# A change to a kernel

A Trainium2 kernel in raw Bass. Each change is traced through the code before it is run; then its result is given, and at the end why.

## The inputs

The reference program's inputs, by name, type and shape:

~~~text
x: float32 [4, 512, 128]
ctx_1024: float32 [4, 32, 128]
mask_BxSxS2_bf1: bool [4, 512, 32]
mask_BxS2_bf1: bool [4, 32]
mask_BxS2_ff1: float32 [4, 32]
L0_xattn_qkv_w: float32 [384, 128]
L0_xattn_qkv_b: float32 [384]
L0_xattn_sa_out_w: float32 [128, 128]
L0_xattn_sa_out_b: float32 [128]
L0_xattn_in_proj_w: float32 [384, 128]
L0_xattn_in_proj_b: float32 [384]
L0_xattn_mha_out_w: float32 [128, 128]
L0_xattn_mha_out_b: float32 [128]
L0_xattn_lin1_w: float32 [512, 128]
L0_xattn_lin1_b: float32 [512]
L0_xattn_lin2_w: float32 [128, 512]
L0_xattn_lin2_b: float32 [128]
L0_xattn_ln1_g: float32 [128]
L0_xattn_ln1_b: float32 [128]
L0_xattn_ln2_g: float32 [128]
L0_xattn_ln2_b: float32 [128]
L0_xattn_ln3_g: float32 [128]
L0_xattn_ln3_b: float32 [128]
L0_ffn_w_switch: float32 [128, 8]
L0_ffn_b_switch: float32 [8]
L0_ffn_w1: float32 [8, 128, 512]
L0_ffn_b1: float32 [8, 512]
L0_ffn_w2: float32 [8, 512, 128]
L0_ffn_b2: float32 [8, 128]
L1_xattn_Wq: float32 [128, 128]
L1_xattn_Wkv: float32 [128, 256]
L1_xattn_Wo: float32 [128, 128]
L1_ffn_slot_query: float32 [1, 16, 128]
L1_ffn_d_Wq: float32 [128, 128]
L1_ffn_d_Wk: float32 [128, 128]
L1_ffn_d_Wv: float32 [128, 128]
L1_ffn_d_Wo: float32 [128, 128]
L1_ffn_d_bq: float32 [128]
L1_ffn_d_bk: float32 [128]
L1_ffn_d_bv: float32 [128]
L1_ffn_d_bo: float32 [128]
L1_ffn_c_Wq: float32 [128, 128]
L1_ffn_c_Wk: float32 [128, 128]
L1_ffn_c_Wv: float32 [128, 128]
L1_ffn_c_Wo: float32 [128, 128]
L1_ffn_c_bq: float32 [128]
L1_ffn_c_bk: float32 [128]
L1_ffn_c_bv: float32 [128]
L1_ffn_c_bo: float32 [128]
L1_ffn_e_ln_g: float32 [16, 128]
L1_ffn_e_ln_b: float32 [16, 128]
L1_ffn_e_W1: float32 [16, 128, 512]
L1_ffn_e_b1: float32 [16, 512]
L1_ffn_e_Wg: float32 [16, 128, 512]
L1_ffn_e_bg: float32 [16, 512]
L1_ffn_e_W2: float32 [16, 512, 128]
L1_ffn_e_b2: float32 [16, 128]
L2_xattn_Wq: float32 [64, 128]
L2_xattn_Wk: float32 [64, 128]
L2_xattn_Wv: float32 [64, 128]
L2_xattn_Wout: float32 [128, 64]
L2_ffn_w_g: float32 [128, 8]
L2_ffn_c_fc: float32 [8, 128, 512]
L2_ffn_c_proj: float32 [8, 512, 128]
L3_xattn_wq: float32 [128, 128]
L3_xattn_bq: float32 [128]
L3_xattn_wk: float32 [128, 128]
L3_xattn_bk: float32 [128]
L3_xattn_wv: float32 [128, 128]
L3_xattn_bv: float32 [128]
L3_xattn_wo: float32 [128, 128]
L3_xattn_bo: float32 [128]
L3_ffn_router_w: float32 [8, 128]
L3_ffn_w1: float32 [8, 128, 256]
L3_ffn_b1: float32 [8, 256]
L3_ffn_w2: float32 [8, 256, 128]
L3_ffn_b2: float32 [8, 128]
~~~

## The kernel

This version passes the check below. Parts that the changes do not touch are left out, as marked.

~~~python
from contextlib import ExitStack
import numpy as np
import concourse.bass as bass
from concourse import mybir
ALU = mybir.AluOpType
ACT = mybir.ActivationFunctionType
AX = mybir.AxisListType
F32 = mybir.dt.float32
BF16 = mybir.dt.bfloat16
F32R = mybir.dt.float32r
U8 = mybir.dt.uint8
U32 = mybir.dt.uint32
P = 128
B = 4
S = 512
D = 128
NK = 32
C = S // P
# ... lines 19 to 27 left out
ATT = {
# ... lines 29 to 88 left out
def turns(k, t):
    return sum(len(tiles_of(i)) for i in range(k)) + sum(i <= t for i in tiles_of(k))
# ... lines 91 to 172 left out
def build(nc, ins, out):
    ctx = ExitStack()
    with ctx:
# ... lines 176 to 180 left out
        def sem(name):
            return ctx.enter_context(nc.semaphore(name))
# ... lines 183 to 189 left out
        xT = sb("xT", [P, B, S])
# ... lines 191 to 235 left out
        KF = {n: sb("kf_" + n, [P, B, ATT[n]["R"]]) for n in ("L1", "L2")}
        VF = {"L1": sb("vf_L1", [P, B, D]), "L2": sb("vf_L2", [P, B, 2 * D])}
# ... lines 238 to 252 left out
        st = sb("st", [P, B * C, 6])
        mv = sb("mv", [P, B * C, 2])
        rstd = sb("rstd", [P, B * C])
# ... lines 256 to 260 left out
        madd_t = sb("madd_t", [P, B, C, NK])
        madd2 = sb("madd2", [P, B, NK])
# ... lines 263 to 266 left out
        lg = sb("lg", [P, B * C, E])
# ... lines 268 to 274 left out
        negmean = sb("negmean", [P, B * C])
# ... lines 276 to 318 left out
        tok_d = {"m2": nc.dram_tensor("tok2", (E * CAP2, D + 1), F32, kind="Internal").ap()}
        res_d = {"m0": nc.dram_tensor("res0", (B * S, D), F32, kind="Internal").ap(),
                 "m2": nc.dram_tensor("res2", (2 * B * S, D), F32, kind="Internal").ap()}
        ps = [ctx.enter_context(nc.psum_tensor(f"ps{i}", [P, 512], F32)) for i in range(8)]
# ... lines 323 to 346 left out
        set_up, lg_read, minus_half, res_ready = sem("set_up"), sem("lg_read"), sem("minus_half"), sem("res_ready")
        var_ready, rstd_ready = tile_sems("var_ready"), tile_sems("rstd_ready")
        tok_ready, turned, xT_ready = sem("tok_ready"), sem("turned"), sem("xT_ready")
        qR_ready = sem("qR_ready")
        proj_mm, proj_ready = sem("proj_mm"), sem("proj_ready")
        out_mm = sem("out_mm")
        kv_rep, k_mm, k_sb, v_mm, v_sb, kv_ready = (sem(n) for n in ("kv_rep", "k_mm", "k_sb", "v_mm", "v_sb", "kv_ready"))
        s_mm, s_max = tile_sems("s_mm"), tile_sems("s_max")
# ... lines 355 to 359 left out
        h_mm, h_act, y_mm, y_used = sem("h_mm"), sem("h_act"), sem("y_mm"), sem("y_used")
        lg_mm, oh_ready, cum_mm = sem("lg_mm"), sem("oh_ready"), sem("cum_mm")
        gate_e, gate_ep, gate_ready, gT_mm, gT_sb, gb_mm = (sem(n) for n in ("gate_e", "gate_ep", "gate_ready", "gT_mm", "gT_sb", "gb_mm"))
        dq_mm, qblk_ready, dv_mm, dv_sb, da_mm, att_ready = (
            sem(n) for n in ("dq_mm", "qblk_ready", "dv_mm", "dv_sb", "da_mm", "att_ready"))
        dmax, dnorm, dp_mm, dp_sb = (tile_sems(n) for n in ("dmax", "dnorm", "dp_mm", "dp_sb"))
        nm_ready, tok_act = sem("nm_ready"), sem("tok_act")
        kb_ready, kr_ready, b3_in, split = sem("kb_ready"), sem("kr_ready"), sem("b3_in"), sem("split")
        x_high, x_low, low_ready = sem("x_high"), sem("x_low"), sem("low_ready")
        x3_dve, x3_gain = sem("x3_dve"), sem("x3_gain")
        o_var, o_rstd = sem("o_var"), sem("o_rstd")
        slot_mm, slot_rows, slot_zero, e_h, e_silu, ey_use = (
            sem(n) for n in ("slot_mm", "slot_rows", "slot_zero", "e_h", "e_silu", "ey_use"))
        def W(name):
            return sq[:, slice(*SQ_AT[name])]
# ... lines 375 to 381 left out
        ident = K("ident")
        def bc(ap, shape, axes):
            for i in axes:
                ap = ap.unsqueeze(i)
            return ap.to_broadcast(shape)
        units0 = {"m0": 0, "whole": 4 * E, "m2": 4 * E + C * B}
        done0 = {"m0": 0, "whole": E, "m2": E + B}
        cols = lambda c: slice(P * c, P * c + P)
        KV = {"L0": 0, "CB": 1, "L3": 2}
        vf_t = {"L1": rep[:, :, :].rearrange("p b (c h k) -> p b c h k", c=2, h=2),
                "L2": vr[0:64, :, :].rearrange("p b (c k) -> p b c k", c=C)}
        keys_in = V("ctxT", 0, B * NK)
# ... lines 394 to 408 left out
        PLACED = {"m0": dict(cap=CAP0, eg=2, ranks=1, whole=0), "m2": dict(cap=CAP2, eg=1, ranks=2, whole=1)}
        for a in PLACED.values():
            a["nb"] = a["cap"] // P
            a["n"] = E - a["whole"]
            a["steps"] = a["cap"] // P
            a["groups"] = a["n"] // a["eg"]
# ... lines 415 to 420 stand in the diff
            return big[:, 2:4, t, :].rearrange("p g (c n) -> p g c n", c=C)[:, :, c, :]
        def moe_load(sp, name, w, F, done):
            for e in range(E):
                sp.dma_start(w[:, e, 0:F], ins[name + "w1"][e]).then_inc(done, 16)
# ... lines 425 to 436 left out
        def _(sp):
# ... lines 438 to 447 left out
            for name, a in PLACED.items():
                nb = E * a["nb"]
                if name == "m2":
# ... lines 451 to 453 left out
            sp.dma_start(mask_tok[:, :, :], ins["mask"].rearrange("b (c p) k -> p (b c) k", p=P)).then_inc(ld_s, 16)
            sp.dma_start(mask2[:, :, :], ins["mask2"].to_broadcast([P, B * NK]).rearrange("p (b k) -> p b k", b=B)).then_inc(ld_s, 16)
            sp.dma_start(mask3[:, :, :], ins["mask3"].to_broadcast([P, B * NK]).rearrange("p (b k) -> p b k", b=B)).then_inc(ld_s, 16)
# ... lines 457 to 476 left out
            def placed_traffic(name, k):
                a = PLACED[name]
                g0 = PLACED["m0"]["groups"]
                if name == "m2":
# ... lines 481 to 516 left out
        def _(pe):
# ... lines 518 to 547 left out
            def project(name):
# ... lines 549 to 552 left out
                def stage(t):
                    pe.wait_ge(xT_ready, turns(k, t))
                    mm(ps[2 * t + 1][0:width, :], w, xT[:, t, :], start=True, stop=True).then_inc(proj_mm, 1)
                return stage
            def out_tokens(name):
# ... lines 558 to 560 left out
                def stage(t):
                    if t not in tiles_of(k):
                        pe.wait_ge(tok_ready, 4 * k + t + 1)
                    else:
                        pe.wait_ge(xT_ready, turns(k, t))
# ... lines 566 to 569 left out
                    last.then_inc(out_mm, 1)
                return stage
            def up(f):
                k, blk = n["turn"] - 1, n["blk"]
                n["blk"] += 1
                def stage(t):
                    if f == 0:
                        pe.wait_ge(xT_ready, turns(k, t))
                        pe.wait_ge(ld_w2, 32)
                    if f >= 2:
                        pe.wait_ge(blk_sb[t], blk - 1)
                    mm(ps[2 * t + 1 - f % 2][:, :], W("L0l1")[:, cols(f)], xT[:, t, :], start=True, stop=True).then_inc(blk_mm[t], 1)
                return stage
            def down():
                blk = n["blk"]
                def stage(t):
                    pe.wait_ge(blk_sb[t], blk)
                    for c in range(C):
                        for f in range(4):
                            last = mm(ps[2 * t + 1][:, cols(c)], big[:, f, t, cols(c)], W("L0l2")[:, cols(f)], start=f == 0, stop=f == 3)
                    last.then_inc(out_mm, 1)
                return stage
            def score(name, u):
                a = ATT[name]
                R, H, cpu, PD = (a[i] for i in ("R", "H", "cpu", "PD"))
                proj, smax, n_att = n["proj"] - 1, n["smax"], n["att"]
                n["smax"] += 1
                def stage(t):
                    if u == 0:
                        pe.wait_ge(kr_ready, KV[name] + 1)
                        pe.wait_ge(proj_ready, 4 * proj + t + 1)
                        pe.wait_ge(qR_ready, 4 * n_att + t + 1)
                        if name == "L3":
                            pe.wait_ge(set_up, 3)
                    if u >= 2:
                        pe.wait_ge(s_max[t], smax - 1)
                    for i in range(cpu):
# ... lines 607 to 609 left out
                        last = mm(o, qR[0:PD, t, cols(u * cpu + i)], KR[name][0:PD, t, 0:R], start=name != "L3", stop=True)
                    last.then_inc(s_mm[t], 1)
                return stage
            def maxima(name):
                H, smax = ATT[name]["H"], n["smax"]
                def stage(t):
                    pe.wait_ge(s_max[t], smax)
                    for c in range(C):
                        last = nc.tensor.transpose(ps[2 * t][0:H, cols(c)], mx[:, C * t + c, 0:H], ident)
                    last.then_inc(m_turned, 1)
                n["att"] += 1
                return stage
            def prob(name, g0):
                a = ATT[name]
                RB, H, PD, m = (a[i] for i in ("RB", "H", "PD", "at_once"))
                att, blk = n["att"] - 1, n["blk"]
                n["blk"] += m
                rows = PD // a["G"]
                def stage(t):
                    if g0 == 0:
                        pe.wait_ge(mT_ready, 4 * att + t + 1)
                        pe.wait_ge(set_up, 2)
                    else:
                        pe.wait_ge(blk_sb[t], blk)
                    o = lambda g: ps[2 * t + 1 - g % 2][0:RB, :]
                    for g in range(g0, g0 + m):
                        mine = slice(rows * g, rows * (g + 1))
                        mm(o(g), KB[name][mine, t, g * RB:(g + 1) * RB], qT[mine, t, :], start=True, stop=False)
# ... lines 638 to 641 left out
            def mix(name):
                a = ATT[name]
                hb, dh = a["hb"], a["dh"]
                blk = n["blk"]
                n["mix"] += 1
                G, RB, z_at = a["G"], a["RB"], hb * dh
                group = lambda j: 32 * j // (hb * dh)
                mine = lambda j: K(name + "_of")[:, 32 * j % (hb * dh):32 * j % (hb * dh) + 32]
                def stage(t):
                    pe.wait_ge(kv_ready, KV[name] + 1)
                    pe.wait_ge(blk_sb[t], blk)
# ... lines 653 to 660 left out
                    for j in range(4):
                        last = mm(ps[2 * t + 1][32 * j:32 * j + 32, :], mine(j), big[:, group(j), t, :],
# ... lines 663 to 665 left out
                        last = mm(ps[2 * t][32 * j:32 * j + 32, :], VB[name][:, t, 32 * j:32 * j + 32], big[:, group(j), t, :],
                                  start=True, stop=True)
                    last.then_inc(av_mm, 1)
                return stage
# ... lines 670 to 681 stand in the diff
                n["after_average"] = 1
# ... lines 683 to 695 stand in the diff
                k = n["turn"] - 1
                def stage(t):
                    pe.wait_ge(xT_ready, turns(k, t))
                    for c in range(C):
                        last = mm(ps[2 * t + 1][:, c * E:(c + 1) * E], xT[:, t, cols(c)], wr[name], start=True, stop=True)
                    last.then_inc(lg_mm, 1)
                return stage
            def values():
                k = n["turn"] - 1
                def stage(t):
                    pe.wait_ge(xT_ready, turns(k, t))
                    for c in range(C):
                        last = mm(ps[2 * t][:, cols(c)], xT[:, t, cols(c)], W("Dv"), start=True, stop=True)
                    last.then_inc(dv_mm, 1)
                return stage
            def dscore(g):
                proj = n["proj"] - 1
                def stage(t):
                    if g == 0:
                        pe.wait_ge(proj_ready, 4 * proj + t + 1)
                    else:
                        pe.wait_ge(dv_sb, t + 1)
                    mm(ps[2 * t + 1 - g][:, :], qblk[:, 8 * g:8 * g + 8, :].rearrange("p h s -> p (h s)"), qT[:, t, :],
                       start=True, stop=True).then_inc(blk_mm[t], 1)
                n["blk"] += 1
                return stage
            def dturn(g):
                def stage(t):
                    pe.wait_ge(dnorm[t], g + 1)
                    for c in range(C):
                        last = nc.tensor.transpose(ps[2 * t + 1 - g][:, cols(c)], big[:, g, t, cols(c)], ident)
                    last.then_inc(dp_mm[t], 1)
                return stage
            def daverage():
                def stage(t):
                    pe.wait_ge(dp_sb[t], 2)
                    o = ps[2 * t][:, 0:2 * P]
                    for c in range(C):
                        last = mm(o, r[:, C * t + c, :], probs_T(t, c), start=c == 0, stop=c == C - 1)
                    last.then_inc(da_mm, 1)
                return stage
            def scale(where):
# ... lines 738 to 753 left out
                def stage(t):
                    pe.wait_ge(idx_ready, t + 1)
                    pe.wait_ge(named_ready, t + 1)
                    for c in range(C * t, C * t + C):
                        last = mm(ps[1][:, 0:2 * E], rank_hot[:, c, :], named[:, c, :, :].rearrange("p a b -> p (a b)"),
                                  start=c == 0, stop=c == B * C - 1)
                    if t == B - 1:
                        last.then_inc(inv_mm, 1)
                return stage
            def fuse():
                def stage(t):
                    if t == 0:
                        pe.wait_ge(ld_vo, 16)
                        pe.wait_ge(ld_c, 32)
                        mm(ps[7][:, 0:D], W("L0v"), W("L0so"), start=True, stop=True)
                        mm(ps[7][:, D:2 * D], V("L0bv").to_broadcast([P, P]), W("L0so"), start=True, stop=True).then_inc(fuse_mm, 1)
                return stage
            def keys():
                def stage(t):
                    if t == 0:
                        pe.wait_ge(ld_w, 16)
                        pe.wait_ge(fused, 2)
                        prepare("L0", keys_in)
                return stage
            def sum_fetched():
                def stage(t):
                    pe.wait_ge(back[t], 16 * 2)
                    for c in range(C):
                        for q in range(2):
                            last = mm(ps[2 * t][:, cols(c)], diagonal(B * C * q + C * t + c), yg[:, t, q, c, :], start=q == 0, stop=q == 1)
                    last.then_inc(out_mm, 1)
                return stage
            make = dict(sum=sum_fetched, turn=turn, project=project, fuse=fuse, keys=keys, out=out_tokens, up=up, down=down, score=score, maxima=maxima, prob=prob,
                        mix=mix, fscore=fscore, fsoft=fsoft, fout=fout, router=router, values=values, dscore=dscore, dturn=dturn,
# ... lines 788 to 890 left out
                        last = nc.tensor.transpose(ps[b // 4][:, cols(b % 4)], xg[:, g % 2, b * (D + 1):b * (D + 1) + D] if name == "m2" else xg0[:, g * gb + b, :], ident)
# ... lines 892 to 954 left out
                def stage(t):
                    pe.wait_ge(x_low, t + 1)
                    pe.wait_ge(lg_read, t + 1)
                    if t == 0:
                        pe.wait_ge(split, 16)
                    for f in range(2):
                        mix_product(0, t, f, ps[2 * t + f][:, :])
                    mix_units.append(n["h"])
                return stage
            make["first"] = first
            def mixture(w, F, loaded, bias):
# ... lines 966 to 985 left out
                def gates_turned():
                    pe.wait_ge(gate_ready, 1)
                    pe.wait_ge(y_used, 3)
                    nc.tensor.transpose(ps[6][:, 0:P], gate[:, :, :].rearrange("p a b -> p (a b)"), ident).then_inc(gT_mm, 1)
                def bias_rows(tiles):
                    pe.wait_ge(gT_sb, 1)
                    for t in tiles:
                        if t != 1:
                            pe.wait_ge(y_used, (4, 0, 5, 6)[t])
                        mine = slice(C * E * t, C * E * (t + 1))
# ... lines 996 to 1011 left out
            def slot_experts():
# ... lines 1013 to 1015 left out
                nc.tensor.transpose(ps[1][:, 0:P], hrow, ident).then_inc(slot_mm, 1)
# ... lines 1017 to 1032 left out
                for f in range(4):
                    last = nc.tensor.transpose(ps[6][:, cols(f)], uu[:, cols(f)], ident)
# ... lines 1035 to 1044 left out
                nc.tensor.transpose(ps[7][:, 0:P], orow[:, :], ident).then_inc(slot_mm, 1)
# ... lines 1046 to 1053 left out
            wavefront(make, SEQ2)
            placed("m2", 1, ld_m2, None, ["L3"])
            keep_busy(ps[2], BUSY_RETURN)
            wavefront(make, SEQ3)
            mixture(w3, 256, ld_m3, b2_blocks)
# ... lines 1059 to 1065 stand in the diff
                def stage(t):
                    if t not in tiles_of(k):
                        return
                    act.wait_ge(turned, turns(k, t))
                    if affine:
                        A(xT[:, t, :], ps[2 * t][:, :], ACT.Identity, bias=V("b" + affine), scale=V("g" + affine)).then_inc(xT_ready, 1)
                    elif src == "soft":
                        A(big[:, 0, t, 256:256 + P * width], ps[2 * t][:, 0:P * width], ACT.Identity).then_inc(xT_ready, 1)
                    else:
                        A(xT[:, t, :], ps[2 * t][:, :], ACT.Identity).then_inc(xT_ready, 1)
                        if k == LAST_TURN:
                            A(qTR[:, t, :], ps[2 * t][:, :], ACT.Identity).then_inc(x_high, 1)
                return stage
            def project(name):
                k = n["proj"]
                n["proj"] += 1
                bias = {"L0q": "L0bq", "Dk": "Dbk", "CBq": "CBbq", "L3q": "L3bq"}.get(name)
                def stage(t):
                    act.wait_ge(proj_mm, 4 * k + t + 1)
                    A(qT[:, t, :], ps[2 * t + 1][:, :], ACT.Identity, bias=V(bias) if bias else 0.0).then_inc(proj_ready, 1)
                    if name in ("L0q", "CBq", "L3q"):
                        A(qR[:, t, :], ps[2 * t + 1][:, :], ACT.Identity,
                          bias=V(bias) if bias else 0.0).then_inc(qR_ready, 1)
                return stage
            def prob(name, g0):
                a = ATT[name]
                RB, m = a["RB"], a["at_once"]
                blk = n["blk"]
                n["blk"] += m
                def stage(t):
                    if name == "L3":
                        act.wait_ge(set_up, 3)
                    bias = m3c[:, t:t + 1] if name == "L3" else 0.0
                    for g in range(g0, g0 + m):
                        act.wait_ge(blk_mm[t], blk + g - g0 + 1)
                        A(big[0:RB, g, t, :], ps[2 * t + 1 - g % 2][0:RB, :], ACT.Exp, bias=bias, scale=a["scale"]).then_inc(blk_sb[t], 1)
                return stage
            def fsoft(name):
                smax, f = n["smax"], n["soft"]
                n["soft"] += 1
                def stage(t):
                    act.wait_ge(s_max[t], smax)
                    A(soft(name, t), soft(name, t), ACT.Exp, scale=ATT[name]["scale"]).then_inc(f_exp, 1)
                return stage
            def counted(name, u=None):
                n["smax"] += 1
            def up(f):
                blk = n["blk"]
                n["blk"] += 1
                def stage(t):
                    act.wait_ge(blk_mm[t], blk + 1)
                    A(big[:, f, t, :], ps[2 * t + 1 - f % 2][:, :], ACT.Relu, bias=V("L0bl1", f)).then_inc(blk_sb[t], 1)
                return stage
            def dscore(g):
                blk = n["blk"]
                n["blk"] += 1
                def stage(t):
                    act.wait_ge(dmax[t], g + 1)
                    A(big[:, g, t, :], ps[2 * t + 1 - g][:, :], ACT.Exp, bias=dm[:, t, g:g + 1],
                      scale=ATT["CB"]["scale"], accum_out=dsum[:, t, g:g + 1]).then_inc(blk_sb[t], 1)
                return stage
            def dturn(g):
                def stage(t):
                    act.wait_ge(dp_mm[t], g + 1)
                    A(big[:, 2 + g, t, :], ps[2 * t + 1 - g][:, :], ACT.Identity).then_inc(dp_sb[t], 1)
# ... lines 1131 to 1146 stand in the diff
                a = ATT[name]
                act.wait_ge(kb_ready, KV[name] + 1)
                A(KR[name][0:a["PD"], :, :], KB[name][0:a["PD"], :, :], ACT.Identity).then_inc(kr_ready, 1)
            def heads():
                def stage(t):
                    if t == B - 1:
                        round_keys("L0")
                return stage
            make = dict(stats=stats, scale=scale, turn=turn, project=project, prob=prob, up=up, dscore=dscore, dturn=dturn, score=counted, fscore=counted, fsoft=fsoft)
            make["heads"] = heads
            def chances():
                act.wait_ge(gate_e, n["moe"] + 1)
                A(ga[:, :, :], ga[:, :, :], ACT.Exp).then_inc(gate_ep, 1)
                n["moe"] += 1
            def whole_high():
                for t in range(B):
                    act.wait_ge(xT_ready, turns(WHOLE_TURN, t))
                    A(qTR[:, t, :], xT[:, t, :], ACT.Identity).then_inc(x_high, 1)
            def whole_expert(fn):
                for t in range(B):
                    if t >= 2:
                        act.wait_ge(gy_mm, done0["whole"] + t - 1)
                    for f in range(4):
                        act.wait_ge(h_mm, n["h"] + 1)
                        A(hid[:, t % 2, f, 0:S], ps[2 + f][:, :], fn).then_inc(h_act, 1)
                        n["h"] += 1
            def placed(name, k, fn, bias):
                a = PLACED[name]
                for i in range(a["n"]):
                    e = i + a["whole"]
                    if name == "m2" and i == 2:
                        round_keys("L3")
                    if i >= 2 or name == "m2":
                        act.wait_ge(gy_mm, done0[name] + (a["steps"] * (i - 1) if i else -1))
                    for f in range(4):
                        for j in range(a["pieces"]):
                            u = n["h"] - units0[name]
                            act.wait_ge(h_mm, n["h"] + 1)
                            A(hid[:, i % 2, f, j * a["N"]:(j + 1) * a["N"]], ps[2 + u % 4][:, 0:a["N"]], fn,
                              bias=V(bias, e * 4 + f) if bias else 0.0).then_inc(h_act, 1)
                            n["h"] += 1
            def mix_unit(e, t, f):
                act.wait_ge(h_mm, n["h"] + 1)
                bank = ps[2 * t + f] if e == 0 else ps[(2 * (e * B + t) + f) % 6]
                A(big[:, 2 * (e % 2) + f, t, :], bank[:, :], ACT.Gelu, bias=V("m3b1", 2 * e + f)).then_inc(h_act, 1)
                n["h"] += 1
            def first():
                def stage(t):
                    for f in range(2):
                        mix_unit(0, t, f)
                return stage
            make["first"] = first
            def mixture():
                for i in range(B, E * B):
                    if i == LEAD + B - 1:
                        act.wait_ge(gT_mm, 1)
                        A(gateT, ps[6][:, 0:P], ACT.Identity).then_inc(gT_sb, 1)
# ... lines 1204 to 1211 left out
            A(early[:, :], half[:, 0:1], ACT.Identity)
# ... lines 1213 to 1217 left out
            A(eu, uu, ACT.Silu).then_inc(e_silu, 1)
            act.wait_ge(e_h, 2)
            A(eg, gg, ACT.Silu).then_inc(e_silu, 1)
# ... lines 1221 to 1225 left out
            placed("m2", 1, ACT.Gelu, None)
            wavefront(make, SEQ3)
            chances()
            mixture()
        @block.vector
        def _(dve):
            v = nc.vector
            n = dict(chain=0, out=0, smax=0, att=0, lg=0, norm=0, fold=0, two=0, mix=0, soft=0)
            nb = B * C
            def link(i):
                n["chain"] += 1
                i.then_inc(dve_chain, 1)
                dve.wait_ge(dve_chain, n["chain"])
            def chunks(t):
# ... lines 1240 to 1245 stand in the diff
                d = r if dst == "r" else x
                def stage(t):
                    tt = chunks(t)
                    if fold:
                        dve.wait_ge(res_ready, 4 * (fold - 1) + t + 1)
                    if added == "out":
                        dve.wait_ge(out_mm, 4 * out_k + t + 1)
                        bank = ps[2 * t + 1]
                        if out_k == 0 and t == 0:
                            dve.wait_ge(fused, 2)
                        before = d[:, tt, :] if out_k else bc(ROW("so_b"), [P, C, D], [1])
# ... lines 1257 to 1266 stand in the diff
                        link(v.tensor_tensor(x[:, tt, :], x[:, tt, :], xn[:, tt, :], ALU.add))
                    elif added == "m2":
                        dve.wait_ge(out_mm, 4 * out_k + t + 1)
                        link(v.tensor_tensor(x[:, tt, :], x[:, tt, :], ps[2 * t][:, :].rearrange("p (c d) -> p c d", c=C), ALU.add))
                    elif added:
                        fetched(added, t)
# ... lines 1273 to 1279 stand in the diff
                    i.then_inc(var_ready[t], 1)
                return stage
            def scale(where):
# ... lines 1283 to 1292 stand in the diff
                        return
                    if where == "xs":
                        i = v.tensor_copy(xs[:, chunks(t), D], K("tokid")[:, chunks(t)])
                    i.then_inc(tok_ready, 1)
                return stage
            def turn(src, width, affine, fold):
                if fold:
                    n["fold"] += 1
                return None
            def score(name, u):
                a = ATT[name]
                R, H, cpu = (a[i] for i in ("R", "H", "cpu"))
                n["smax"] += 1
                smax = n["smax"]
                def stage(t):
                    dve.wait_ge(s_mm[t], smax)
                    c0 = C * t + u * cpu
                    src = ps[2 * t + u % 2][:, 0:cpu * R].rearrange("p (c h k) -> p c h k", c=cpu, h=H)
                    v.tensor_reduce(mx[:, c0:c0 + cpu, 0:H], src, AX.X, ALU.max).then_inc(s_max[t], 1)
                return stage
            def maxima(name):
                H, att = ATT[name]["H"], n["att"]
                n["att"] += 1
                def stage(t):
                    dve.wait_ge(m_turned, 4 * att + t + 1)
                    v.tensor_copy(mT[0:H, t, :], ps[2 * t][0:H, :]).then_inc(mT_ready, 1)
                return stage
            def fscore(name):
                n["smax"] += 1
                smax, H = n["smax"], ATT[name]["H"]
# ... lines 1323 to 1333 stand in the diff
                n["soft"] += 1
                def stage(t):
                    dve.wait_ge(f_exp, 4 * f + t + 1)
                    total = rs[:, chunks(t), 0:H]
                    link(v.tensor_reduce(total, soft(name, t), AX.X, ALU.add))
                    link(v.reciprocal(total, total))
                    v.tensor_tensor(soft(name, t), soft(name, t), bc(total, [P, C, H, NK], [3]), ALU.mult).then_inc(tok_ready, 1)
                return stage
            def mix(name):
                att, k = n["att"] - 1, n["mix"]
                n["mix"] += 1
                fold = n["fold"]
                G, hb, dh, H = (ATT[name][i] for i in ("G", "hb", "dh", "H"))
                turn_k = MIX_TURN[name]
                def by_token(t):
                    if name == "L0":
                        dve.wait_ge(res_ready, 4 * (fold - 1) + t + 1)
                    for j in range(2):
                        dve.wait_ge((z_mm, av_mm)[j], 4 * k + t + 1)
                        mine = slice(C * t + 2 * j, C * t + 2 * j + 2)
                        both = ps[2 * t + j][:, 0:2 * G * (hb * dh + hb)].rearrange("p (a n) -> p a n", a=2 * G)
                        parts = rs[:, mine, :].rearrange("p c h -> p (c h)")[:, 0:2 * H].rearrange("p (a h) -> p a h", h=hb)
                        link(v.reciprocal(parts, both[:, :, hb * dh:]))
                        i = v.tensor_tensor(xn[:, mine, :].rearrange("p c d -> p (c d)").rearrange("p (a h d) -> p a h d", a=2 * G, h=hb),
# ... lines 1358 to 1360 left out
                def stage(t):
# ... lines 1362 to 1368 left out
                    dve.wait_ge(av_mm, 4 * att + t + 1)
                    v.tensor_tensor(xT[:, t, :], ps[2 * t][:, :], rz[:, :], ALU.mult).then_inc(tok_ready, 1)
                return stage
            def router(name):
                k = n["lg"]
                n["lg"] += 1
                def stage(t):
                    dve.wait_ge(lg_mm, 4 * k + t + 1)
                    s_ = ps[2 * t + 1][:, 0:C * E].rearrange("p (c e) -> p c e", e=E)
                    if name == "wr0":
                        link(v.tensor_tensor(lg[:, chunks(t), :], s_, bc(ROW("sw_b"), [P, C, E], [1]), ALU.add))
                    elif name == "wr3":
                        v.tensor_copy(lg[:, chunks(t), :], s_).then_inc(lg_read, 1)
                    else:
                        link(v.tensor_copy(lg[:, chunks(t), :], s_))
                return stage
            def values():
                def stage(t):
                    dve.wait_ge(dv_mm, t + 1)
                    v.tensor_copy(r[:, chunks(t), :], ps[2 * t][:, :].rearrange("p (c d) -> p c d", c=C)).then_inc(dv_sb, 1)
                return stage
            def dscore(g):
                blk = dblk0 + g
                def stage(t):
                    dve.wait_ge(blk_mm[t], blk + 1)
                    link(v.tensor_reduce(dm[:, t, g:g + 1], ps[2 * t + 1 - g][:, :], AX.X, ALU.max))
                    v.tensor_scalar(dm[:, t, g:g + 1], dm[:, t, g:g + 1], -ATT["CB"]["scale"], None, ALU.mult).then_inc(dmax[t], 1)
# ... lines 1396 to 1398 left out
                def stage(t):
                    dve.wait_ge(blk_sb[t], dblk0 + g + 1)
                    link(v.reciprocal(drs[:, t, g:g + 1], dsum[:, t, g:g + 1]))
                    v.tensor_scalar(big[:, g, t, :], big[:, g, t, :], drs[:, t, g:g + 1], None, ALU.mult).then_inc(dnorm[t], 1)
# ... lines 1403 to 1414 left out
            def first_largest(src, dst, kk):
# ... lines 1416 to 1420 left out
                v.tensor_tensor(dst, gt[:, kk, :], bc(gs[:, kk], [P, m, E], [2]), ALU.is_equal).then_inc(oh_ready, 1)
# ... lines 1422 to 1431 left out
                def stage(t):
                    first_largest(lg[:, chunks(t), :], oh[:, chunks(t), :], chunks(t))
# ... lines 1434 to 1457 left out
            def prepared(name):
# ... lines 1459 to 1471 left out
                RB, PD = a["RB"], a["PD"]
# ... lines 1473 to 1479 left out
            def fuse():
                def stage(t):
                    if t == 0:
                        dve.wait_ge(fuse_mm, 1)
                        v.tensor_tensor(W("L0v"), ps[7][:, 0:D], ident, ALU.add).then_inc(fused, 1)
                        dve.wait_ge(ld_r0, 16)
                        v.tensor_tensor(ROW("so_b"), ROW("so_b"), ps[7][:, D:2 * D], ALU.add).then_inc(fused, 1)
                return stage
            def keys():
                def stage(t):
                    if t == 0:
                        dve.wait_ge(ld_r, 32)
                        prepared("L0")
                return stage
            def heads():
                def stage(t):
                    if t == B - 1:
                        v.memset(neg[:, :].bitcast(F32), 0.0).then_inc(set_up, 1)
                        dve.wait_ge(set_up, 1)
                        v.tensor_copy(neg[0:16, :], neg_in).then_inc(set_up, 1)
                        v.tensor_copy(tri[:, :], K("tri"))
                        v.tensor_copy(ones[:, :], K("ones"))
# ... lines 1502 to 1504 left out
            def fold_keys():
# ... lines 1506 to 1511 left out
                    v.tensor_tensor(vf_t["L1"][:, :, c, :, :], bc(part(1, P), [P, B, 2, NK], [2]),
                                    bc(K("L1_dim"), [P, B, 2, NK], [1, 3]), ALU.mult)
                v.tensor_copy(vf_t["L2"], bc(part(3, 64), [64, B, C, NK], [2])).then_inc(f_sb, 1)
            def folded_keys():
                dve.wait_ge(f_mm, 2)
                for h in range(2):
                    v.tensor_copy(KF["L1"][:, :, NK * h:NK * h + NK], ps[1 + 4 * h][:, cols(0)].rearrange("p (b k) -> p b k", b=B))
                v.tensor_copy(KF["L2"][:, :, :], ps[1][:, cols(1)].rearrange("p (b k) -> p b k", b=B)).then_inc(f_sb, 1)
            def folded_values():
                dve.wait_ge(f_mm, 3)
                v.tensor_copy(VF["L1"][:, :, :], ps[3][:, :].rearrange("p (b d) -> p b d", b=B))
# ... lines 1523 to 1531 left out
            def set_masks():
# ... lines 1533 to 1539 left out
                v.tensor_scalar(m3r[:, :, :], mask3[:, :, :], -1.0, 1e4 / ATT["L3"]["scale"], ALU.add, ALU.mult).then_inc(set_up, 1)
            def second_largest():
                v.scalar_tensor_tensor(out=lg2[:, :, :], in0=oh[:, 0:nb, :], scalar=-BIG, in1=lg[:, :, :],
                                       op0=ALU.mult, op1=ALU.add)
                v.tensor_tensor(ga[:, :, :], lg[:, :, :], bc(gm[:, :], [P, nb, E], [2]), ALU.subtract).then_inc(gate_e, 1)
                n["two"] += 1
            def whole_low_of(t):
# ... lines 1547 to 1549 left out
                v.tensor_tensor(whole_low[:, t % 2, :], xT[:, t, :], qTR[:, t, :].bitcast(F32), ALU.subtract).then_inc(low_ready, 1)
# ... lines 1551 to 1640 left out
            v.bn_aggr(mv[:, 0, :], st[:, 0, :]).then_inc(o_var, 1)
# ... lines 1642 to 1668 left out
            dve.wait_ge(gate_e, n["two"])
# ... lines 1670 to 1700 left out
            dve.wait_ge(gate_e, n["two"])
# ... lines 1702 to 1719 left out
        def _(pool):
# ... lines 1721 to 1724 left out
            def link(i):
                n["chain"] += 1
                i.then_inc(pool_chain, 1)
                pool.wait_ge(pool_chain, n["chain"])
            def rstd_of(rows, t, width, done):
                tt = slice(C * t, C * t + width)
                link(g_.tensor_scalar(rstd[0:rows, tt], mv[0:rows, tt, 1], EPS, None, ALU.add))
                g_.tensor_tensor(rstd[0:rows, tt], rstd[0:rows, tt], half[0:rows, 0:width], ALU.pow).then_inc(done, 1)
            def stats(added, dst):
                n["norm"] += 1
                k = n["norm"]
                def stage(t):
# ... lines 1737 to 1739 left out
                    g_.tensor_scalar(rstd[:, tt], mv[:, tt, 1], EPS, None, ALU.add).then_inc(pool_chain, 1)
                    g_.tensor_scalar(negmean[:, tt], mv[:, tt, 0], -1.0, None, ALU.mult)
                    pool.wait_ge(pool_chain, n["chain"])
                    g_.tensor_tensor(rstd[:, tt], rstd[:, tt], half[:, :], ALU.pow).then_inc(rstd_ready[t], 1)
                    pool.wait_ge(rstd_ready[t], k)
                    g_.tensor_tensor(negmean[:, tt], negmean[:, tt], rstd[:, tt], ALU.mult).then_inc(nm_ready, 1)
# ... lines 1746 to 1768 left out
            def scale(where):
# ... lines 1770 to 1772 left out
                def stage(t):
                    pool.wait_ge(x3_dve, t + 1)
                    pool.wait_ge(tok_act, 4 * k + t + 1)
                    tt = slice(C * t, C * t + C)
                    g_.tensor_tensor(xn[:, tt, :], xn[:, tt, :], bc(ROW("g3"), [P, C, D], [1]), ALU.mult).then_inc(x3_gain, 1)
# ... lines 1778 to 1783 left out
                def stage(t):
                    tt = slice(C * t, C * t + C)
                    g_.tensor_tensor(x[:, tt, :], x[:, tt, :], bc(ROW("b3"), [P, C, D], [1]), ALU.add).then_inc(b3_in, 1)
                return stage
            def maxima(name):
                if name not in ("CB", "L3"):
                    return None
                mix, w, width, loaded = ("m2", moe_w, 512, ld_m2) if name == "CB" else ("m3", w3, 256, ld_m3)
                def stage(t):
                    if t == 0:
                        pool.wait_ge(loaded, 32 * E)
                    for e in (2 * t, 2 * t + 1):
                        link(g_.tensor_copy(w1_high[mix][:, e, :], w[:, e, 0:width]))
                        g_.tensor_tensor(w1_low[mix][:, e, :], w[:, e, 0:width], w1_high[mix][:, e, :].bitcast(F32),
                                         ALU.subtract).then_inc(split, 1)
                return stage
            def router(name):
                if name != "wr3":
                    return None
                def stage(t):
                    pool.wait_ge(x_high, B + t + 1)
                    g_.tensor_tensor(xnR[:, t, :], xT[:, t, :], qTR[:, t, :].bitcast(F32), ALU.subtract).then_inc(x_low, 1)
                return stage
            def choose(name):
                def stage(t):
                    pool.wait_ge(oh_ready, t + 1)
                    tt = slice(C * t, C * t + C)
                    g_.tensor_tensor(named[:, tt, :, :], bc(oh[:, tt, :], [P, C, 2, E], [2]),
                                     bc(K("pair")[:, 2 * C * t:2 * C * t + 2 * C].rearrange("p (c j) -> p c j", j=2), [P, C, 2, E], [3]),
                                     ALU.mult).then_inc(named_ready, 1)
# ... lines 1814 to 1831 left out
                def stage(t):
                    if t == 0:
                        pool.wait_ge(cleared, 48)
                    pool.wait_ge(idx_ready, 4 * k + t + 1)
                    for c in range(C * t, C * t + C):
                        send(name, c)
# ... lines 1838 to 1845 left out
            def keys_by_heads(name):
                a = ATT[name]
                k = KV[name]
                PD, H, nk = (a[i] for i in ("PD", "H", "nk"))
# ... lines 1850 to 1855 left out
            def values_by_heads(name):
                a = ATT[name]
                k = KV[name]
                PD, H, RB, G, dh = (a[i] for i in ("PD", "H", "RB", "G", "dh"))
# ... lines 1860 to 1880 left out
                def stage(t):
                    if t == 0:
                        by_heads("L0")
# ... lines 1884 to 1905 left out
            pool.wait_ge(turned, turns(TURNS_TO_SLOTS - 1, B - 1))
# ... lines 1907 to 1988 left out
~~~

## The check

Each version is built for the chip and then run in the instruction-level simulator with its race detector on. The run must end, and the outputs must be finite and agree with the reference within bounds. A version can fail by a data race, a semaphore race, a deadlock, NaN or inf, wrong values, a read of memory that it has not written, or a refusal by the build. The simulator fills memory that was never written with NaN and refuses most reads of bytes that still belong to an earlier tile.

## Change 1, to the kernel above

~~~diff
--- before.py
+++ after.py
@@ -415,6 +415,8 @@
             a["gb"] = a["nb"] * a["eg"]
             a["pieces"] = 1 if a["cap"] <= 512 else 2
             a["N"] = a["cap"] // a["pieces"]
+        def in_bank(t, c):
+            return ps[2 * t + c // 2][:, D * (c % 2):D * (c % 2) + D]
         def soft(name, t):
             return big[:, 0, t, 0:C * ATT[name]["R"]].rearrange("p (c h k) -> p c h k", c=C, h=ATT[name]["H"])
         def probs_T(t, c):
@@ -670,12 +672,16 @@
             def fscore(name):
                 k, R = n["turn"] - 1, ATT[name]["R"]
                 n["smax"] += 1
-                def stage(t):
+                H = ATT[name]["H"]
+                def stage(t):
+                    pe.wait_ge(set_up, 3)
+                    mask = bc(madd_t[:, t, :, :], [P, C, H, NK], [2]) if name == "L1" else bc(madd2[:, t, :], [P, C, H, NK], [1, 1])
+                    mm(ps[2 * t + 1][:, 0:C * R], ident, mask, start=True, stop=False)
                     pe.wait_ge(xT_ready, turns(k, t))
                     pe.wait_ge(f_sb, 3)
                     for q in range(C):
                         c = 2 * (q % 2) + q // 2 if name == "L1" else q
-                        last = mm(ps[2 * t + 1][:, R * q:R * (q + 1)], xT[:, t, cols(c)], KF[name][:, t, :], start=True, stop=True)
+                        last = mm(ps[2 * t + 1][:, R * q:R * (q + 1)], xT[:, t, cols(c)], KF[name][:, t, :], start=False, stop=q == C - 1)
                     last.then_inc(s_mm[t], 1)
                 return stage
             def fsoft(name):
@@ -683,13 +689,17 @@
             def fout(name):
                 k = n["turn"] - 1
                 def stage(t):
-                    pe.wait_ge(xT_ready, turns(k, t))
+                    for j in (1, 0):
+                        if not j:
+                            pe.wait_ge(xT_ready, turns(k, t))
+                        mine = slice(C * t + 2 * j, C * t + 2 * j + 2)
+                        mm(ps[2 * t + j][:, 0:2 * D], ident, x[:, mine, :].rearrange("p c d -> p (c d)"), start=True, stop=False)
                     for i in range(ATT[name]["H"]):
                         for j in range(2):
                             half_ = slice(64 * j, 64 * j + 64)
                             w = VF[name].shape[2]
                             last = mm(ps[2 * t + j][:, w * i:w * (i + 1)], big[half_, 0, t, 256 + P * i:256 + P * (i + 1)], VF[name][half_, t, :],
-                                      start=True, stop=True)
+                                      start=False, stop=i == ATT[name]["H"] - 1)
                     last.then_inc(out_mm, 1)
                 return stage
             def router(name):
@@ -1059,7 +1069,7 @@
         @block.scalar
         def _(act):
             A = nc.scalar.activation
-            n = dict(turn=0, proj=0, blk=0, h=0, moe=0, norm=0, scale=0, smax=0, soft=0)
+            n = dict(turn=0, proj=0, blk=0, h=0, moe=0, norm=0, scale=0, smax=0, soft=0, out=0)
             def turn(src, width, affine, fold):
                 k = n["turn"]
                 n["turn"] += 1
@@ -1131,16 +1141,28 @@
                 return stage
             def stats(added, dst):
                 n["norm"] += 1
-                return None
+                n["summed"] = added == "out2"
+                if added in ("out", "out2", "m2"):
+                    n["out"] += 1
+                if added != "out2":
+                    return None
+                out_k = n["out"] - 1
+                def stage(t):
+                    act.wait_ge(out_mm, 4 * out_k + t + 1)
+                    for j in range(2):
+                        mine = slice(C * t + 2 * j, C * t + 2 * j + 2)
+                        A(x[:, mine, :].rearrange("p c d -> p (c d)"), ps[2 * t + j][:, 0:2 * D], ACT.Identity)
+                return stage
             def scale(where):
                 k, norm = n["scale"], n["norm"]
                 n["scale"] += 1
                 src = r if norm in (2, 3, NORM_X3) else x
                 dst = {"xn": xn, "xs": xs, "x3": xn}[where]
+                summed = n["summed"]
                 def stage(t):
                     act.wait_ge(nm_ready, 4 * k + t + 1)
                     for c in range(C * t + C - ACT_SHARE, C * t + C):
-                        last = A(dst[:, c, 0:D], src[:, c, :], ACT.Identity, bias=negmean[:, c:c + 1], scale=rstd[:, c:c + 1])
+                        last = A(dst[:, c, 0:D], in_bank(t, c - C * t) if summed else src[:, c, :], ACT.Identity, bias=negmean[:, c:c + 1], scale=rstd[:, c:c + 1])
                     last.then_inc(tok_act, 1)
                 return stage
             def round_keys(name):
@@ -1240,6 +1262,7 @@
                 return slice(C * t, C * t + C)
             def stats(added, dst):
                 n["norm"] += 1
+                n["summed"] = added == "out2"
                 fold, out_k = n["fold"], n["out"]
                 if added in ("out", "out2", "m2"):
                     n["out"] += 1
@@ -1257,10 +1280,6 @@
                         link(v.tensor_tensor(d[:, tt, :], before, bank[:, :].rearrange("p (c d) -> p c d", c=C), ALU.add))
                     elif added == "out2":
                         dve.wait_ge(out_mm, 4 * out_k + t + 1)
-                        for j in range(2):
-                            mine = slice(C * t + 2 * j, C * t + 2 * j + 2)
-                            i = v.tensor_tensor(d[:, mine, :], d[:, mine, :], ps[2 * t + j][:, 0:2 * D].rearrange("p (c d) -> p c d", c=2), ALU.add)
-                        link(i)
                     elif added == "x3":
                         dve.wait_ge(x3_gain, t + 1)
                         dve.wait_ge(b3_in, t + 1)
@@ -1273,7 +1292,7 @@
                     else:
                         dve.wait_ge(ld_x[t], 16)
                     for c in range(C):
-                        i = v.bn_stats(st[:, C * t + c, :], d[:, C * t + c, :])
+                        i = v.bn_stats(st[:, C * t + c, :], in_bank(t, c) if added == "out2" else d[:, C * t + c, :])
                     link(i)
                     for c in range(C):
                         i = v.bn_aggr(mv[:, C * t + c, :], st[:, C * t + c, :])
@@ -1283,10 +1302,11 @@
                 k = n["norm"]
                 src = r if (where == "xn" and k in (2, 3)) or where == "x3" else x
                 dst = {"xn": xn, "xs": xs, "x3": xn}[where]
+                summed = n["summed"]
                 def stage(t):
                     dve.wait_ge(rstd_ready[t], k)
                     for c in range(C - ACT_SHARE):
-                        i = v.tensor_scalar(dst[:, C * t + c, 0:D], src[:, C * t + c, :], mv[:, C * t + c, 0:1],
+                        i = v.tensor_scalar(dst[:, C * t + c, 0:D], in_bank(t, c) if summed else src[:, C * t + c, :], mv[:, C * t + c, 0:1],
                                             rstd[:, C * t + c:C * t + c + 1], ALU.subtract, ALU.mult)
                     if where == "x3":
                         i.then_inc(x3_dve, 1)
@@ -1323,11 +1343,9 @@
                 def stage(t):
                     dve.wait_ge(s_mm[t], smax)
                     s_ = ps[2 * t + 1][:, 0:C * ATT[name]["R"]].rearrange("p (c h k) -> p c h k", c=C, h=H)
-                    mask = bc(madd_t[:, t, :, :], [P, C, H, NK], [2]) if name == "L1" else bc(madd2[:, t, :], [P, C, H, NK], [1, 1])
                     top = mx[:, chunks(t), 0:H]
-                    link(v.tensor_tensor(soft(name, t), s_, mask, ALU.add))
-                    link(v.tensor_reduce(top, soft(name, t), AX.X, ALU.max))
-                    v.tensor_tensor(soft(name, t), soft(name, t), bc(top, [P, C, H, NK], [3]), ALU.subtract).then_inc(s_max[t], 1)
+                    link(v.tensor_reduce(top, s_, AX.X, ALU.max))
+                    v.tensor_tensor(soft(name, t), s_, bc(top, [P, C, H, NK], [3]), ALU.subtract).then_inc(s_max[t], 1)
                 return stage
             def fsoft(name):
                 f, H = n["soft"], ATT[name]["H"]
~~~

### Trace

1. Hunks in order.
 - `in_bank(t, c)`: a 128-column view of `ps[2t + c//2]`.
 - PE `fscore`: waits `set_up` 3, writes the mask into `ps[2t+1]` by an `ident` product, then accumulates scores.
 - PE `fout`: writes residual `x` into `ps[2t+1]` and `ps[2t]` by `ident`, then accumulates.
 - ACT: counter `out`; a `stats` stage for "out2" copying both banks to `x`; `scale` reads the bank when `summed`.
 - DVE: `stats` loses its add, `bn_stats` and `scale` read the bank; `fscore` loses its mask add.

2. `fscore` values. The identity product writes columns 0 to C*R with start, and four products add to disjoint R-wide pieces. The R values follow from the code: `fout` reads 128*H transposed columns, so L1 has H=2, R=64 (256 columns) and L2 has H=1, R=32 (128 columns). Both fit one bank. Old code added the mask at PSUM piece q against `madd_t[:, t, q]`; the new moving operand has the same c, h, k order, so the permutation `c = 2*(q%2)+q//2` is unaffected. Three free dimensions with zero steps are in the moving operand, and `daverage` already pairs a multi-dimension moving operand with a flat output.

3. Accumulation. The start product clears the bits of the whole bank and sets those of its columns; the Trainium skill's PSUM page says later products without start then add. All score columns lie inside the mask columns. `stop` appears only on the last piece, and the same page measures `last_mm` as having no effect on hardware. Values are sound.

4. Who writes `madd_t` and `madd2` before PE reads them? `set_masks` ends with `.then_inc(set_up, 1)`; `heads` makes the earlier two increments. So `set_up` 3 marks the end of `set_masks`. Its middle lines are left out, but old DVE `fscore` read both masks, so they are written earlier on DVE. Could the wait hang? DVE had to pass `set_masks` before its own `fscore(0)`, and L3 `score` already waits for 3. No new cycle is visible.

5. Is `ps[2t+1]` free before the mask product? The waits for `xT_ready` and `f_sb` 3 now come after it. Take two groups of old readers. An earlier `stats` on DVE reads `ps[2t+1]`, then `scale` raises `tok_ready`, which the preceding PE turn needs. `folded_keys` reads `ps[1]` and `ps[5]`, and `folded_values` reads `ps[3]`; `f_sb` used to protect these. Now protection can come from DVE order: these are plain functions, not stages, and if they run before the wavefront that holds L1's `scale`, that tile's `tok_ready` follows them. `set_up` 3 may cover them as well. The calls are left out, so this is a residual risk, with no printed line showing a race.

6. `fout` for t=0: j=1 writes `ps[1]` before the `xT_ready` wait. Its last readers are DVE's `tensor_reduce` and subtract, which raise `s_max`; ACT then raises `f_exp`, DVE normalises and raises `tok_ready`, and the soft turn on PE comes after that. For j=0, `ps[0]` holds the turned probabilities that ACT reads; the `xT_ready` wait stands before this write. Tiles 1 to 3 repeat this on their own pairs, t=3 on banks 7 and 6.

7. `fout` values. L1 has w=128: i=0 and 1 fill columns 0:128 and 128:256 of bank j, giving chunk 2j+i. L2 has w=256 and one i. Identity put `x[:, 4t+2j : 4t+2j+2, :]` in those 256 columns, the same residual that DVE added. Each bank gets one start before its adds.

8. Is `x` settled when PE reads it? DVE writes it last, for L2 after ACT and Pool. DVE's write precedes the `tok_ready` chain. ACT's copy from L1 precedes ACT's `scale` and later `fsoft`, whose `f_exp` DVE needs before `tok_ready`. The chain reaches PE before `fout`. ACT's overwrite of `x` waits for `out_mm`, after PE's read.

9. ACT counter. It increments for "out", "out2" and "m2", exactly as DVE's; `4 * out_k + t + 1` therefore names the same value. `summed` is set at every `stats` and captured when `scale` is made. ACT always copies to `x`, while old DVE used `d`; the sequence naming `dst` is left out, and `d` would have to be `x` for the residual form.

10. Removed link on DVE. The add's `link` protected `bn_stats` from stale `d`; now `bn_stats` reads PSUM after `out_mm`, so it has no such dependency. `link(i)` after `bn_stats` remains. In `fscore`, the reduction is still linked before `top` is used. Each DVE instruction has at most one tensor input from PSUM, and ACT may read PSUM.

11. New concurrent access: after `out_mm`, ACT copies `ps[2t]`, `ps[2t+1]` while DVE runs `bn_stats` on the same banks, unordered. Later `scale` may also overlap on bank 2t+1, depending on `ACT_SHARE`. The Trainium skill's PSUM page says two engines on one bank and quadrant collide on hardware, reads against reads included. Both are reads, though, so the bytes depend on no order; a race in the simulator's memory sense needs a write. Whether its detector also models bank collisions is not shown.

12. Are these late bank reads finished before reuse? The next PE turn transposes `dst`, whose parts carry `tok_ready` (DVE) and `tok_act` (ACT). Both increments follow the bank reads on strict FIFO engines. The turn's own waits are left out, but it reads both engines' chunks already. Only later does PE write `ps[2t+1]`.

13. Weighing. Values, counts, accumulation and operand rules hold. The riskiest access is ACT and DVE reading one bank together, a true hardware hazard but without a write; next is the mask product ahead of `f_sb`, closed by `tok_ready` order if the folded functions run before L1's `scale`. The forecast leans to a pass, with B the leading way to fail.

Verdict before the run: it passes the check (chance of passing: 58 in 100).

### Result

The version failed with a data race.

~~~text
PsumBankConflict: PSUM bank conflict (core 0): DVE READ(ps0) and the earlier Activation READ(ps0) both use PSUM bank 0, partitions 0-31, and nothing orders them: the earlier instruction is Activation instruction #149 and engine DVE is only synchronized with Activation instructions through #147.
Prior Instruction I-3452 : ACT Activation wait:S[out_mm]>=13 out=[dt.float32@x_set:[[2048, 128], [1, 256]]] in=[dt.float32@ps0_set:[[512, 128], [1, 256]], 0, 1, 0] func=ActivationFunctionType.Identity 
Current Instruction I-4724 : DVE BNStats wait:S[out_mm]>=13 out=[dt.float32@st_set:[[96, 128], [1, 6]]] in=[dt.float32@ps0_set:[[512, 128], [1, 128]]] 
~~~

## Trying a fix

Step 11 names this pair. The message's ACT Identity copy and DVE `BNStats` both wait only for `out_mm` 13 (`out_k` 3, `t` 0), and both read `ps0`, bank 0. The new ACT `stats` stage set it off. The repair tried here orders DVE after the copy. Whether the same slip can recur in `scale`, where ACT reads bank `2t+1`, depends on `ACT_SHARE`.

~~~diff
--- before.py
+++ after.py
@@ -365,4 +365,5 @@
         dmax, dnorm, dp_mm, dp_sb = (tile_sems(n) for n in ("dmax", "dnorm", "dp_mm", "dp_sb"))
         nm_ready, tok_act = sem("nm_ready"), sem("tok_act")
+        x_summed = sem("x_summed")
         kb_ready, kr_ready, b3_in, split = sem("kb_ready"), sem("kr_ready"), sem("b3_in"), sem("split")
         x_high, x_low, low_ready = sem("x_high"), sem("x_low"), sem("low_ready")
@@ -1142,5 +1143,4 @@
             def stats(added, dst):
                 n["norm"] += 1
-                n["summed"] = added == "out2"
                 if added in ("out", "out2", "m2"):
                     n["out"] += 1
@@ -1152,5 +1152,6 @@
                     for j in range(2):
                         mine = slice(C * t + 2 * j, C * t + 2 * j + 2)
-                        A(x[:, mine, :].rearrange("p c d -> p (c d)"), ps[2 * t + j][:, 0:2 * D], ACT.Identity)
+                        last = A(x[:, mine, :].rearrange("p c d -> p (c d)"), ps[2 * t + j][:, 0:2 * D], ACT.Identity)
+                    last.then_inc(x_summed, 1)
                 return stage
             def scale(where):
@@ -1159,9 +1160,8 @@
                 src = r if norm in (2, 3, NORM_X3) else x
                 dst = {"xn": xn, "xs": xs, "x3": xn}[where]
-                summed = n["summed"]
                 def stage(t):
                     act.wait_ge(nm_ready, 4 * k + t + 1)
                     for c in range(C * t + C - ACT_SHARE, C * t + C):
-                        last = A(dst[:, c, 0:D], in_bank(t, c - C * t) if summed else src[:, c, :], ACT.Identity, bias=negmean[:, c:c + 1], scale=rstd[:, c:c + 1])
+                        last = A(dst[:, c, 0:D], src[:, c, :], ACT.Identity, bias=negmean[:, c:c + 1], scale=rstd[:, c:c + 1])
                     last.then_inc(tok_act, 1)
                 return stage
@@ -1253,5 +1253,5 @@
         def _(dve):
             v = nc.vector
-            n = dict(chain=0, out=0, smax=0, att=0, lg=0, norm=0, fold=0, two=0, mix=0, soft=0)
+            n = dict(chain=0, out=0, smax=0, att=0, lg=0, norm=0, fold=0, two=0, mix=0, soft=0, copied=0)
             nb = B * C
             def link(i):
@@ -1264,4 +1264,7 @@
                 n["norm"] += 1
                 n["summed"] = added == "out2"
+                copied = n["copied"]
+                if added == "out2":
+                    n["copied"] += 1
                 fold, out_k = n["fold"], n["out"]
                 if added in ("out", "out2", "m2"):
@@ -1280,4 +1283,5 @@
                         link(v.tensor_tensor(d[:, tt, :], before, bank[:, :].rearrange("p (c d) -> p c d", c=C), ALU.add))
                     elif added == "out2":
+                        dve.wait_ge(x_summed, 4 * copied + t + 1)
                         dve.wait_ge(out_mm, 4 * out_k + t + 1)
                     elif added == "x3":
~~~

ACT raises `x_summed` after both copies, so `bn_stats` and DVE's `scale` read the banks later. ACT's `scale` reads `x`; `var_ready` and `nm_ready` order that read after its own copy. The count is four per "out2". New risks are the extra semaphore, a cycle through left-out stages, and a `dst` other than `x`. Later bank reuse still rests on turn waits that are not printed. A pass is likelier than not. Chance of passing: 80 in 100.

The patched version passed the check.

The pass confirms that ordering DVE's bank reads after ACT's copy clears the conflict; it was not run on a chip. This cures the fault. The copy and `bn_stats` no longer overlap, and ACT's `scale` gives up its bank read for `x`. That hunk was not tested alone: whether ACT and DVE would have met in bank `2t+1` there depends on `ACT_SHARE`, which is not printed. The kept `out_mm` wait on DVE is redundant, since `x_summed` follows it. An alternative place is `bn_stats`, which could read `x` after the same wait.

## Why change 1 failed

The deciding rule is in the message and on the Trainium skill's PSUM page: two engines may not use one bank and quadrant unordered, reads included.

Before change 1, DVE alone read these banks at this point, in its add, and both engines' `scale` read SBUF.

A chip can be harmed when the reads overlap: the page measures ScalarE-read with VectorE-read raising `PSUM_COLLISION`, with mostly wrong data. This kernel's chip run: not run.

The trace in hindsight. Step 11 found the exact pair, then dropped it: "Both are reads, though, so the bytes depend on no order; a race in the simulator's memory sense needs a write." It added that whether the detector models bank collisions "is not shown". That a race needs a write was assumed: no printed line says so, and the page that step 11 cites counts reads against reads. That the bytes depend on no order is false for a chip by the same page, which measures wrong data in colliding readers. The two equal waits on `out_mm`, with no line between the engines, already showed that nothing orders the two reads.

Step 13 repeats the error with "a true hardware hazard but without a write" and ranks it as a risk, not as a certain failure.

Step 5's doubt, the mask product ahead of `f_sb`, names no second fault that a run shows: the patched version keeps those `fscore` lines and passed. Step 11's possible overlap in `scale` turns on `ACT_SHARE`, whose value is not printed; in the patched version only DVE's `scale` still reads the banks.

To carry over. When a change moves an operand from SBUF to PSUM or adds a second engine that reads a bank, list every engine that reads or writes that bank, whichever semaphore releases it, and require an order between any two on one bank and quadrant, even when both only read.
